# A change to a kernel

A Trainium2 kernel in raw Bass. Each change is traced through the code before it is run; then its result is given, and at the end why.

## The inputs

From the reference program:

~~~python
kernel_name = 'mk_adaln_d2_jaxref_r8_ff32f7'
~~~

The reference program's inputs, by name, type and shape:

~~~text
L0_attn_x: float32 [1, 1024, 512]
L0_attn_Wq: float32 [512, 512]
L0_attn_Wk: float32 [128, 512]
L0_attn_Wv: float32 [128, 512]
L0_attn_Wo: float32 [512, 512]
L0_ffn_gate_w: float32 [512, 8]
L0_ffn_up_w: float32 [512, 1024]
L0_ffn_down_w: float32 [1024, 512]
L0_ffn_fc1_w: float32 [512, 256]
L0_ffn_fc2_w: float32 [256, 512]
L0_ffn_expert_w: float32 [256, 256]
L0_ffn_ln_gamma: float32 [512]
L0_ffn_ln_beta: float32 [512]
L0_c: float32 [1, 512]
L0_wmod: float32 [512, 3072]
L1_attn_w_down: float32 [128, 512]
L1_attn_b_down: float32 [128]
L1_attn_w_up: float32 [512, 128]
L1_attn_b_up: float32 [512]
L1_attn_gate1: float32 []
L1_attn_hy_in_w: float32 [552, 128]
L1_attn_hy_conv_w: float32 [288, 1, 7]
L1_attn_hy_conv_b: float32 [288]
L1_attn_hy_dt_bias: float32 [4]
L1_attn_hy_A_log: float32 [4]
L1_attn_hy_D: float32 [4]
L1_attn_hy_fcD_w: float32 [4, 256]
L1_attn_hy_norm_w: float32 [256]
L1_attn_hy_out_w: float32 [128, 256]
L1_ffn_w1: float32 [1376, 512]
L1_ffn_w3: float32 [1376, 512]
L1_ffn_w2: float32 [512, 1376]
L1_ffn_lora_A1: float32 [16, 512]
L1_ffn_lora_B1: float32 [1376, 16]
L1_ffn_lora_A3: float32 [16, 512]
L1_ffn_lora_B3: float32 [1376, 16]
L1_ffn_lora_A2: float32 [16, 1376]
L1_ffn_lora_B2: float32 [512, 16]
L1_c: float32 [1, 512]
L1_wmod: float32 [512, 3072]
~~~

## The kernel

This version passes the check below. Parts that the changes do not touch are left out, as marked.

~~~python
from contextlib import ExitStack
import concourse.bass as bass
from concourse import mybir
F32 = mybir.dt.float32
F32R = mybir.dt.float32r
I32 = mybir.dt.int32
BF16 = mybir.dt.bfloat16
ALU = mybir.AluOpType
ACT = mybir.ActivationFunctionType
AXX = mybir.AxisListType.X
P = 128
T = 1024
D = 512
NT = T // P
KC = D // P
# ... lines 16 to 18 left out
EPS = 1e-5
NEG = -3.0e38
HID0, LAT, NE = 1024, 256, 8
# ... lines 22 to 30 left out
HT_W, ACT_W, WR_W = 0, 8192, 8192 + 22528
X_B = SB0 + 4 * AR_WORDS
XN_B = X_B + 16384
RAW_B = XN_B + 8192
FULL_B = RAW_B + 8192
# ... lines 36 to 38 left out
WR_B = SB0 + 4 * WR_W
# ... lines 40 to 42 left out
        self.at = {}
    def add(self, name):
        assert name not in self.at, name
        self.at[name] = (self.n, 0)
# ... lines 47 to 51 left out
    def before(self, name, turn=0):
        base, per = self.at[name]
        return base + turn * per if per else base
class Banks:
    def __init__(self):
        self.count = [0] * 8
        self.at = {}
        self.next = 0
    def add(self, name, bank=None):
# ... lines 61 to 64 left out
        self.at[name] = (bank, self.count[bank], 0)
# ... lines 66 to 75 left out
        for b in range(8):
            self.count[b] = start[b] + turns * per[b]
# ... lines 78 to 94 stand in the diff
W2_PIECES = (HC1 + 1) // 2
W2_AHEAD = 4
def plan():
    banks, pieces, prods = Banks(), Order(), Order()
# ... lines 99 to 108 left out
        banks.add(name, bank=b)
    banks.attn = list(banks.count)
    banks.add("modT")
    for hf in range(2):
        for c in range(KC):
            banks.add(("aT", hf, c))
    def turned(L, hf):
        for c in range(KC):
            banks.add(("ln", L, hf, c))
# ... lines 118 to 121 left out
    for hf in range(2):
# ... lines 123 to 129 left out
    for hf in range(2):
# ... lines 131 to 137 left out
    for kind, y, hf in MIXER:
# ... lines 139 to 153 left out
        elif kind == "scale":
            banks.add(("rbc", y, hf))
        elif kind == "lora":
            for c in range(2):
# ... lines 158 to 176 stand in the diff
    for k in range(W2_AHEAD):
        banks.add(("lora2", k))
    for hf in range(2):
        banks.add(("h1", "E", 0, hf))
# ... lines 181 to 207 left out
    for hf in range(2):
# ... lines 209 to 211 left out
    for hf in range(2):
# ... lines 213 to 242 left out
FILL = (("v", 1), ("q", 1, 0), ("q", 1, 1), ("q", 2, 0), ("q", 2, 1))
# ... lines 244 to 295 left out
def adaln_two_blocks(nc, a, out):
    banks, pieces, prods = plan()
    with ExitStack() as ctx:
        cursor = [MISC_B]
        def at(name, shape, dt, offset=None):
            if offset is None:
                offset = cursor[0]
                size = 4 if dt in (F32, F32R) else 2
                for n in shape[1:]:
                    size *= n
                cursor[0] += (size + 31) // 32 * 32
            return nc.alloc_sbuf_tensor_at(name, shape, dt, offset=offset)
        def sem(name):
            return ctx.enter_context(nc.semaphore(name))
# ... lines 310 to 320 left out
        K = 256
        hT = [ar(HT_W, KC, T), ar(HT_W + KC * T, KC, T)]
        x = at("x", [P, NT, D], F32, X_B)
        xnb = at("xnb", [P, 4, D], F32, XN_B)
        raw = at("raw", [P, 2, 1024], F32, RAW_B)
        full = at("full", [P, 2, D], F32, FULL_B)
# ... lines 327 to 365 left out
        Wg = [ar(ACT_W + 60 * K, KC, NE), ar(ACT_W + 60 * K + 32, KC, NE)]
# ... lines 367 to 378 left out
        dg = at("dg", [P, 4, P], F32, WR_B + 8 * 1024)
# ... lines 380 to 386 left out
        Wuo = at("Wuo", [P, D], F32, WR_B + 12 * 1024)
        rt = at("rt", [P, NT, D], F32, WR_B + 16 * 1024)
        Abc = at("Abc", [P, D], F32, WR_B + 32 * 1024)
        Bbc = at("Bbc", [P, D], F32, WR_B + 34 * 1024)
        t36 = at("t36", [P, D], F32, WR_B + 36 * 1024)
        t38 = at("t38", [P, D], F32, WR_B + 38 * 1024)
        gT = [ar(ACT_W, HC1, T), ar(ACT_W + 44 * K, HC1, T)]
        W13 = [[ar(WR_W + 16 * K * 0 + (8 * s) * K, 2, KC, P), ar(WR_W + (8 * s + 4) * K, 2, KC, P)] for s in range(2)]
# ... lines 395 to 405 left out
        modc = at("modc", [P, 40], F32)
# ... lines 407 to 416 stand in the diff
        ymv = at("ymv", [P, 2, 2], F32)
# ... lines 418 to 429 left out
        C_C, C_G, C_BD, C_CW, C_CB, C_D, C_NW = 0, 8, 9, 10, 12, 14, 16
        ps = ctx.enter_context(nc.psum_tensor("ps", [P, 8, 512], F32))
# ... lines 432 to 435 left out
        full_b = [sem(f"bank{b}_full") for b in range(8)]
        read_b = [sem(f"bank{b}_read") for b in range(8)]
        raw_in = [sem(f"raw{s}_loaded") for s in range(2)]
        piece_done, piece_scaled = sem("piece_split"), sem("piece_scaled")
# ... lines 440 to 443 left out
                                                    ("cols_loaded", "ident_loaded", "mask_loaded"))
# ... lines 445 to 450 stand in the diff
        q_part, k_lo, q_lo = sem("first_query_part_ready"), sem("first_key_lo_ready"), sem("first_query_lo_ready")
# ... lines 452 to 474 left out
        pr_first, pr_hi, pr_lo = sem("factor_ready"), sem("product_hi_ready"), sem("product_lo_ready")
        y_var, y_rstd, x_mlp = sem("mlp_variance_ready"), sem("mlp_rstd_ready"), sem("x_after_mlp_ready")
        ab_in, ab_ready, rn_ready, xb_ready, r_ready = (
            sem("mixer_rows_loaded"), sem("mixer_rows_ready"), sem("mixer_rest_centred"),
            sem("mixer_rest_shifted"), sem("mixer_rest_ready"))
        yz_ready, sq_ready, ho_ready = sem("yz_ready"), sem("yz_squared"), sem("hydra_out_ready")
        eps_ready, hor_ready = sem("eps_ready"), sem("hydra_out_copied")
        ms_ready, mr_ready, dg_ready = sem("mean_squares_ready"), sem("inverse_rms_ready"), sem("inverse_rms_diagonal_ready")
# ... lines 483 to 487 left out
        dve_c, act_c, pool_c = sem("vector_chain"), sem("scalar_chain"), sem("gpsimd_chain")
        def filled(eng, job, turn=0):
            b, n = banks.get(job, turn)
            eng.wait_ge(full_b[b], n + 1)
            return b
        def evacuated(eng, job, turn=0):
            b, n = banks.get(job, turn)
            eng.wait_ge(read_b[b], n + 1)
        def bank_of(eng, job, turn=0):
            b, n = banks.get(job, turn)
            if not (isinstance(n, int) and n == 0):
                eng.wait_ge(read_b[b], n)
            return b
        def piece_slot(name):
            return pieces.at[name][0] % 2
        def raw_loaded(eng, name, turn=0):
            base, per = pieces.at[name]
            eng.wait_ge(raw_in[base % 2], 16 * (base // 2 + 1) + (8 * per * turn if per else 0))
# ... lines 506 to 512 stand in the diff
            eng.wait_ge(ln_lo_g, 2 * split_turn(L, hf) + 2)
        class Chain:
            def __init__(self, eng, s):
                self.eng, self.s, self.n, self.turn = eng, s, 0, None
            def link(self, ins):
                ins.then_inc(self.s, 1)
                self.n += 1
                if self.turn is None:
                    self.eng.wait_ge(self.s, self.n)
                else:
                    self.eng.wait_ge(self.s, self.turn * self.per + self.n)
# ... lines 524 to 540 left out
        def _(sp):
# ... lines 542 to 642 left out
            sp.dma_start(Abc[:, :], row(5)).then_inc(ab_in, 16)
            sp.dma_start(Bbc[:, :], row(4)).then_inc(ab_in, 16)
            sp.dma_start(t36[:, :], row(6)).then_inc(ab_in, 16)
            sp.dma_start(t38[:, :], rowin("bup")).then_inc(ab_in, 16)
            load_piece("hout", a["hout"], 2 * P)
# ... lines 648 to 654 stand in the diff
            for part, n in Q_ROWS:
                sp.dma_start(Ast[R * r:R * (r + n), :], lora_parts[part, :, 0:2432].unsqueeze(0).to_broadcast([n, R, 2432]))\
# ... lines 657 to 665 left out
            sp.wait_ge(r_ready, NT)
# ... lines 667 to 678 left out
        def _(pe):
            def mm(outp, lhs, rhs, start, stop):
                return nc.tensor.matmul(outp, lhs, rhs, start=start, stop=stop, skip_group_check=True)
            def mm3(outp, lhs, rhs, start, stop):
                mm(outp, lhs[0], rhs[0], start, False)
                mm(outp, lhs[0], rhs[1], False, False)
                return mm(outp, lhs[1], rhs[0], False, stop)
            def hilo(pair, f):
                return f(pair[0]), f(pair[1])
            def ln_turn(L, hf):
                pe.wait_ge(ln_xn, 8 * L + 4 * hf + 4)
                for c in range(KC):
                    b = bank_of(pe, ("ln", L, hf, c))
                    for t in range(4):
                        last = nc.tensor.transpose(ps[:, b, t * P:(t + 1) * P], xnb[:, t, c * P:(c + 1) * P],
                                                   ident[:, :])
                    last.then_inc(full_b[b], 1)
# ... lines 696 to 701 stand in the diff
                pe.wait_ge(wm0_in[kc], 16)
                for q in range(4):
                    last = mm(ps[32 * q:32 * q + 32, b, 0:256], sc32[:, kc, :, :].rearrange("p l m -> p (l m)"), wm0[:, kc, 256 * q:256 * q + 256],
                              kc == 0, kc == KC - 1)
            last.then_inc(full_b[b], 1)
# ... lines 707 to 711 left out
            last.then_inc(full_b[b], 1)
# ... lines 713 to 741 left out
            def s_unit(h, s):
                slot = s % 2
# ... lines 744 to 827 left out
            for s in range(NS):
# ... lines 829 to 831 left out
                if s < 2 * len(FILL):
                    job, half = FILL[s // 2], range(2 * (s % 2), 2 * (s % 2) + 2)
# ... lines 834 to 858 left out
            for hf in range(2):
                for c in range(KC):
# ... lines 861 to 863 left out
                    last.then_inc(full_b[b], 1)
            weights(pe, ("wo", 1))
            for t in range(NT):
# ... lines 867 to 870 left out
                for kc in range(KC):
                    last = mm3(ps[:, b, :], hilo(aTr, lambda h: h[:, kc, tl(t)]), hilo(Wo, lambda w: w[:, kc, :]),
                               kc == 0, kc == KC - 1)
                last.then_inc(full_b[b], 1)
# ... lines 875 to 887 stand in the diff
                        last = mm3(ps[:, b, :], hilo(Wf1, lambda w: w[:, m, kc, :]),
                                   hilo(hT, lambda h: h[:, kc, tok[hf]]), kc == 0, kc == KC - 1)
                    last.then_inc(full_b[b], 1)
# ... lines 891 to 897 left out
            last.then_inc(full_b[b], 1)
# ... lines 899 to 938 left out
            def lora(name, c, turn=0):
# ... lines 940 to 946 left out
            for kind, y, hf in MIXER:
# ... lines 948 to 974 left out
                elif kind == "out":
# ... lines 976 to 986 left out
                    last.then_inc(full_b[b], 1)
                elif kind == "scale":
                    pe.wait_ge(dg_ready, 2 * y + hf + 1)
                    b = bank_of(pe, ("rbc", y, hf))
                    mm(ps[:, b, :], ones[:, :], dg[:, :, :].rearrange("p t n -> p (t n)"), True, True)\
                        .then_inc(full_b[b], 1)
                elif kind == "lora":
                    pe.wait_ge(lst_in, 16 * 9)
# ... lines 995 to 1012 stand in the diff
                        last.then_inc(full_b[b], 1)
            def lora2(c):
# ... lines 1015 to 1026 stand in the diff
                lora(("L", 0), 2 * i + 3, i)
                gated(("L", 0), ("w13", "even"), 0, turn=i)
                lora(("L", 1), 2 * i + 4, i)
                gated(("L", 1), ("w13", "L", 0), 1, turn=i)
# ... lines 1031 to 1033 left out
            def down(q, c, t):
                b = bank_of(pe, ("down", q, t)) if c == 0 else banks.get(("down", q, t))[0]
                last = mm3(ps[:, b, :], hilo(gT, lambda h: h[:, c, tl(4 * q + t)]), W2[c], c == 0, c == HC1 - 1)
                if c == HC1 - 1:
                    last.then_inc(full_b[b], 1)
# ... lines 1039 to 1051 left out
                    down(1, c, t)
        @block.scalar
# ... lines 1054 to 1067 stand in the diff
                    .then_inc(read_b[b], 1)
            def ln_second(hf, c):
                b = filled(act, ("ln", 2, hf, c))
                A(h2T[:, c, tok[hf]], ps[:, b, :], ACT.Identity, scale=modc[:, 20 + c:21 + c], bias=modc[:, 16 + c:17 + c])\
                    .then_inc(read_b[b], 1)
            def split_hi(job, dst):
                b = filled(act, job)
                A(dst, ps[:, b, :], ACT.Copy).then_inc(sp_hi, 1)
            tok = [slice(0, HALF), slice(HALF, T)]
            act.wait_ge(c_in, 16)
            A(sce[:, :], cols[:, 0:9], ACT.Exp, scale=-1.0).then_inc(c_exp, 1)
# ... lines 1079 to 1133 left out
            def head_body(n):
                for k in range(NTU):
# ... lines 1136 to 1140 left out
                    A(pr[:, k % PRING, :], ps[:, 4 + k % 2, :], ACT.Exp, scale=float(DH) ** -0.5).then_inc(exp_done, 1)
# ... lines 1142 to 1145 left out
                for c in range(KC):
                    split_hi(("aT", hf, c), aTr[0][:, c, tok[hf]])
# ... lines 1148 to 1154 stand in the diff
                    split_hi(("fc1", hf, m), lat[0][:, m, tok[hf]])
            def relu_unit(i, j, hf):
                name = ("up", j, hf)
                s = prods.at[name][0] % 2
                b = filled(act, name, i)
                A(full[:, s, :], ps[:, b, :], ACT.Relu).then_inc(pr_first, 1)
                evacuated(act, name, i)
                A(u[0][:, bass.ds(2 * i + j, 1), tok[hf]].rearrange("p o n -> p (o n)"), xnb[:, s, :], ACT.Copy)\
                    .then_inc(pr_hi, 1)
# ... lines 1164 to 1184 left out
            for t in range(NT):
# ... lines 1186 to 1191 left out
                A(full[:, t % 2, :], ps[:, b, :], ACT.Copy, scale=s2[:, t:t + 1]).then_inc(read_b[b], 1)
# ... lines 1193 to 1196 left out
            def squares(y, hf):
                for m in range(2):
                    act.wait_ge(yz_ready, 4 * y + 2 * hf + m + 1)
                    if y == 1:
# ... lines 1201 to 1207 stand in the diff
                elif kind == "mid":
                    b = filled(act, ("mid", hf))
                    A(midf[:, tok[hf]], ps[:, b, :], ACT.Gelu, bias=cols[:, C_BD:C_BD + 1]).then_inc(read_b[b], 1)
                elif kind == "in":
                    if y == 1:
                        act.wait_ge(yz_ready, 2 * hf + 2)
                    for m in range(2):
                        b = filled(act, ("xs", y, hf, m))
                        A(xs[:, m, tok[hf]], ps[:, b, :], ACT.Silu, scale=cols[:, C_CW + m:C_CW + m + 1],
                          bias=cols[:, C_CB + m:C_CB + m + 1]).then_inc(read_b[b], 1)
# ... lines 1218 to 1222 left out
                elif kind == "out":
                    b = filled(act, ("hout", y, hf))
                    if y == 0:
                        A(hor[:, tok[hf]], ps[:, b, :], ACT.Copy).then_inc(read_b[b], 1)
                    else:
                        act.wait_ge(ho_ready, hf + 1)
                        A(hor[:, tok[hf]], ps[:, b, :], ACT.Copy, scale=alf[:, 1:2]).then_inc(read_b[b], 1)
# ... lines 1230 to 1232 left out
                    if 2 * y + hf:
                        act.wait_ge(mr_ready, 2 * y + hf)
# ... lines 1235 to 1260 stand in the diff
            gate_unit(0, ("F", 1), 1, (1,))
            with act.Fori(0, HC1 // 2 - 1) as i:
                w13_hi(("w13", "L", 0), 1, ("lora3", "L", 0), i)
                gate_unit(i, ("L", 0), 2 * i + 2)
                w13_hi(("w13", "L", 1), 0, ("lora3", "L", 1), i)
                gate_unit(i, ("L", 1), 2 * i + 3)
            def w2_hi(c):
                act.wait_ge(w2_scaled, c + 1)
                A(W2[c][0], raw[:, piece_slot(("w2", c // 2)), D * (c % 2):D * (c % 2) + D], ACT.Copy).then_inc(w_hi, 1)
# ... lines 1270 to 1278 left out
        def _(dve):
            V = nc.vector
            chain = Chain(dve, dve_c)
            link = chain.link
            tok = [slice(0, HALF), slice(HALF, T)]
            def ln_stat(hf, t):
                chain.tick(V.bn_stats(st[:, t, :], x[:, 4 * hf + t, :]))
            def ln_finish(L, hf):
                chain.wait()
                for t in range(4):
                    ins = V.bn_aggr(mv[:, hf, t, :], st[:, t, :])
# ... lines 1290 to 1296 stand in the diff
                    before = divmod(2 * L + hf - 1, 2)
                    if before[0] in SPLIT_LNS:
                        ln_split(dve, *before)
                    else:
                        filled(dve, ("ln", *before, KC - 1))
# ... lines 1302 to 1316 stand in the diff
                V.tensor_tensor(dst, ps[:, b, :], hi.bitcast(F32), ALU.subtract).then_inc(read_b[b], 1)
            def floor_gate(v, tmp):
                link(V.tensor_scalar(tmp, v, 0.0, 2.0, ALU.is_ge, ALU.mult))
                link(V.scalar_tensor_tensor(out=v, in0=v, scalar=-1.0, in1=v, op0=ALU.mult, op1=ALU.max))
# ... lines 1321 to 1323 left out
            V.memset(mh[:, :], -0.5).then_inc(consts, 1)
            V.memset(eps[:, :], EPS).then_inc(eps_ready, 1)
# ... lines 1326 to 1399 left out
            def s_unit(h, s):
                i, g0, heads, kh = SUNITS[s]
                slot = s % 2
# ... lines 1403 to 1474 left out
            def add_x(job, t, other):
                b = filled(dve, job)
                V.tensor_tensor(x[:, t, :], ps[:, b, :], other, ALU.add).then_inc(read_b[b], 1)
                return job
            for t in range(NT):
# ... lines 1480 to 1483 left out
                if t % 4 == 3:
                    evacuated(dve, ("wo", t))
                    ln_stat(t // 4, 3)
                    ln_finish(1, t // 4)
                if t == 3:
# ... lines 1489 to 1499 stand in the diff
            b = filled(dve, "gateT")
            for t in range(NT):
                ins = V.max(top[:, t, :], ps[:, b, NE * t:NE * t + NE])
            ins.then_inc(read_b[b], 1)
# ... lines 1504 to 1508 left out
            V.tensor_tensor(gg[:, :], gg[:, :], gb0[:, :], ALU.mult).then_inc(gg_ready, 1)
# ... lines 1510 to 1559 left out
            def merge(piece, jobs, turn=0):
                s = raw_loaded(dve, piece, turn)
                for which, job in enumerate(jobs):
                    b = filled(dve, job, turn)
                    r = raw[:, s, 512 * which:512 * which + 512]
                    V.scalar_tensor_tensor(out=r, in0=ps[:, b, :], scalar=2.0, in1=r, op0=ALU.mult, op1=ALU.add)\
                        .then_inc(read_b[b], 1)
            def centred(t):
                V.scalar_tensor_tensor(out=rt[:, t, :], in0=x[:, t, :], scalar=mv[:, t // 4, t % 4, 0:1], in1=Abc[:, :],
                                       op0=ALU.subtract, op1=ALU.mult).then_inc(rn_ready, 1)
            def rest(t):
# ... lines 1571 to 1589 stand in the diff
                        n = 4 * y + 2 * hf + m
                        b = filled(dve, ("fd", y, hf, m))
                        if y:
                            dve.wait_ge(sq_ready, n - 3)
                        V.scalar_tensor_tensor(out=yz[:, m, tok[hf]], in0=ps[:, b, :], scalar=cols[:, C_D + m:C_D + m + 1],
                                               in1=xs[:, m, tok[hf]], op0=ALU.add, op1=ALU.mult).then_inc(read_b[b], 1)
# ... lines 1596 to 1602 left out
                elif kind == "dg":
# ... lines 1604 to 1606 left out
                    V.tensor_tensor(dg[:, :, :], ident[:, :].unsqueeze(1).to_broadcast([P, 4, P]),
                                    hrs[:, :].unsqueeze(2).to_broadcast([P, 4, P]), ALU.mult).then_inc(dg_ready, 1)
                elif kind == "scale":
# ... lines 1610 to 1612 left out
                    if y == 0:
                        V.tensor_tensor(o, ps[:, b, :], hor[:, tok[hf]], ALU.mult).then_inc(ho_ready, 1)
                        dve.wait_ge(ho_ready, hf + 1)
                        nc.vector.sem_inc(read_b[b], 1)
                    else:
                        filled(dve, ("z", 1, hf, 1))
                        V.tensor_tensor(o, ps[:, b, :], hor[:, tok[hf]], ALU.mult).then_inc(read_b[b], 1)
# ... lines 1620 to 1644 stand in the diff
                    k = prods.before(pn, i)
                    s = prods.at[pn][0] % 2
                    evacuated(dve, ("h1", *name, hf), i)
                    b = filled(dve, ("h3", *name, hf), i)
                    V.tensor_tensor(xnb[:, s, :], ps[:, b, :], full[:, s, :], ALU.mult).then_inc(read_b[b], 1)
                    dve.wait_ge(pr_hi, k + 1)
                    V.tensor_tensor(gT[1][:, bass.ds(c, 1), tok[hf]].rearrange("p o n -> p (o n)"), xnb[:, s, :],
                                    gT[0][:, bass.ds(c, 1), tok[hf]].rearrange("p o n -> p (o n)").bitcast(F32),
                                    ALU.subtract).then_inc(pr_lo, 1)
# ... lines 1654 to 1682 left out
        def _(pool):
            chain = Chain(pool, pool_c)
            link = chain.link
# ... lines 1686 to 1688 left out
            def split(name, n, hi, lo, turn=0, loaded=False, last=True, at=0):
# ... lines 1690 to 1695 left out
                ins = nc.gpsimd.tensor_tensor(lo, r, hi.bitcast(F32), ALU.subtract)
                if last:
                    ins.then_inc(piece_done, 1)
            count = nc.gpsimd.alloc_register("count_waited_for")
            def wait_before(sem_, value):
                if isinstance(value, int):
                    pool.wait_ge(sem_, value)
                else:
                    nc.gpsimd.reg_add(count, value, 0)
                    pool.wait_ge(consts, 1)
# ... lines 1706 to 1717 stand in the diff
                nc.gpsimd.tensor_tensor(rsw[:, n, :], rsw[:, n, :], sinb[:, tok[n // 2]], ALU.mult).then_inc(rope_sin, 1)
            def key_lo(hf):
# ... lines 1720 to 1748 left out
            def weighing(h):
# ... lines 1750 to 1755 left out
                for l, (n0, n1) in enumerate(((0, split_at), (split_at, MODW))):
                    if n0 == n1:
                        continue
                    for kc in range(KC):
# ... lines 1760 to 1762 left out
                        if kc:
                            ins = nc.gpsimd.tensor_tensor(wsum[:, n0:n1], wsum[:, n0:n1], to, ALU.add)
# ... lines 1765 to 1806 left out
            for j in range(KC):
                k, half = divmod(j, 2)
# ... lines 1809 to 1857 left out
            def rest(t):
                pool.wait_ge(rn_ready, t + 1)
                nc.gpsimd.tensor_tensor(x[:, t, :], x[:, t, :], Bbc[:, :], ALU.add).then_inc(xb_ready, 1)
            def w13_lo(slot, name, k):
                pool.wait_ge(w_hi, k + 1)
                nc.gpsimd.tensor_tensor(W13[slot][1].rearrange("p a b c -> p (a b c)"), raw[:, piece_slot(name), :],
                                        W13[slot][0].rearrange("p a b c -> p (a b c)").bitcast(F32),
                                        ALU.subtract).then_inc(piece_done, 1)
# ... lines 1866 to 1872 left out
            ins.then_inc(piece_done, 1)
            for kind, y, hf in MIXER_POOL:
                if kind == "out":
                    pool.wait_ge(ms_ready, 2 * y + hf + 1)
# ... lines 1877 to 1898 stand in the diff
                w13_lo(1, ("w13", "L", 0), 2 * i + 3)
                w13_lo(0, ("w13", "L", 1), 2 * i + 4)
            for c in range(HC1):
                pool.wait_ge(w_hi, HC1 + c + 1)
                ins = nc.gpsimd.tensor_tensor(W2[c][1], raw[:, piece_slot(("w2", c // 2)), D * (c % 2):D * (c % 2) + D],
                                              W2[c][0].bitcast(F32), ALU.subtract)
                if c % 2 or c == HC1 - 1:
                    ins.then_inc(piece_done, 1)
# ... lines 1907 to 1919 left out
def _layout(np, i):
# ... lines 1921 to 1935 left out
    rest = np.concatenate([m0[:, 1024:], m1], axis=1)
# ... lines 1937 to 1986 left out
~~~

## The check

Each version is built for the chip and then run in the instruction-level simulator with its race detector on. The run must end, and the outputs must be finite and agree with the reference within bounds. A version can fail by a data race, a semaphore race, a deadlock, NaN or inf, wrong values, a read of memory that it has not written, or a refusal by the build. The simulator fills memory that was never written with NaN and refuses most reads of bytes that still belong to an earlier tile.

## Change 1, to the kernel above

~~~diff
--- before.py
+++ after.py
@@ -78,17 +78,19 @@
     def get(self, name, turn=0):
         b, c, per = self.at[name]
         return b, (c + turn * per if per else c)
-MIXER = [("mid", 0, 0), ("in", 0, 0), ("ln", 0, 1), ("mid", 0, 1), ("fd", 0, 0), ("in", 0, 1),
-         ("out", 0, 0), ("dg", 0, 0), ("scale", 0, 0), ("fd", 0, 1), ("in", 1, 0), ("out", 0, 1), ("dg", 0, 1),
-         ("rest", 0, 0), ("scale", 0, 1), ("fd", 1, 0), ("in", 1, 1), ("out", 1, 0), ("dg", 1, 0), ("rest", 0, 1),
-         ("scale", 1, 0), ("fd", 1, 1), ("up", 1, 0), ("out", 1, 1), ("dg", 1, 1), ("lora", 1, 1), ("scale", 1, 1),
-         ("up", 1, 1)]
-MIXER_POOL = list(MIXER)
-for k in range(1, len(MIXER)):
-    if MIXER[k][0] == "out" and MIXER[k - 1][0] == "in":
-        MIXER_POOL[k - 1], MIXER_POOL[k] = MIXER[k], MIXER[k - 1]
-MIXER_POOL.remove(("out", 1, 1))
-MIXER_POOL.insert(MIXER_POOL.index(("up", 1, 0)), ("out", 1, 1))
+MIXER = [("mid", 0, 0), ("in", 0, 0), ("fd", 0, 0), ("ln", 0, 1), ("mid", 0, 1), ("out", 0, 0), ("in", 0, 1),
+         ("scale", 0, 0), ("fd", 0, 1), ("in", 1, 0), ("out", 0, 1), ("fd", 1, 0), ("scale", 0, 1), ("in", 1, 1),
+         ("lora", 0, 0), ("out", 1, 0), ("fd", 1, 1), ("scale", 1, 0), ("out", 1, 1), ("up", 0, 0), ("scale", 1, 1),
+         ("up", 0, 1), ("up", 1, 0), ("up", 1, 1)]
+MIXER_ACT = [("mid", 0, 0), ("in", 0, 0), ("ln", 0, 1), ("fd", 0, 0), ("mid", 0, 1), ("out", 0, 0), ("in", 0, 1),
+             ("fd", 0, 1), ("in", 1, 0), ("out", 0, 1), ("fd", 1, 0), ("in", 1, 1), ("out", 1, 0), ("w13", 0, 0),
+             ("fd", 1, 1), ("out", 1, 1)]
+MIXER_DVE = [("fd", 0, 0), ("rows", 0, 0), ("dg", 0, 0), ("scale", 0, 0), ("fd", 0, 1), ("centred", 0, 0), ("dg", 0, 1),
+             ("fd", 1, 0), ("scale", 0, 1), ("centred", 0, 1), ("merge", 0, 0), ("dg", 1, 0), ("rest", 0, 0),
+             ("fd", 1, 1), ("scale", 1, 0), ("rest", 0, 1), ("dg", 1, 1), ("up", 0, 0), ("scale", 1, 1), ("up", 0, 1),
+             ("up", 1, 0), ("up", 1, 1)]
+MIXER_POOL = [("out", 0, 0), ("wup", 0, 0), ("out", 0, 1), ("shift", 0, 0), ("out", 1, 0), ("shift", 1, 1),
+              ("w13", 0, 0), ("out", 1, 1)]
 SPLIT_LNS = (1, 3)
 def split_turn(L, hf):
     return 2 * SPLIT_LNS.index(L) + hf
@@ -158,19 +160,18 @@
                 banks.add(("lora", "F", c))
                 banks.add(("lora3", "F", c))
         elif kind == "up":
-            if hf:
-                turned(3, 0)
-            for t in range(4 * hf, 4 * hf + 4):
+            for t in (4 * y + 2 * hf, 4 * y + 2 * hf + 1):
                 banks.add(("wup", t))
+    turned(3, 0)
     for hf in range(2):
         for j in range(2):
             if (hf, j) == (1, 1):
                 banks.add(("lora", "F", 2))
                 banks.add(("lora3", "F", 2))
             banks.add(("h1", "F", j, hf))
+            if (hf, j) == (0, 0):
+                turned(3, 1)
             banks.add(("h3", "F", j, hf))
-        if hf == 0:
-            turned(3, 1)
     banks.loop([x for j in range(2) for x in
                 [("lora", "L", j), ("lora3", "L", j), ("h1", "L", j, 0), ("h3", "L", j, 0),
                  ("h1", "L", j, 1), ("h3", "L", j, 1)]], HC1 // 2 - 1)
@@ -407,10 +408,12 @@
         mod0c = at("mod0c", [P, 8], F32)
         st = at("st", [P, 4, 6], F32)
         mv = at("mv", [P, 2, 4, 2], F32)
-        ve = at("ve", [P, 4], F32)
+        ve = at("ve", [P, 2, 4], F32)
         rs = at("rs", [P, 2, 4], F32)
         mh = at("mh", [P, 4], F32)
         hms = at("hms", [P, 4], F32)
+        nmean = at("nmean", [P, 2, 4], F32)
+        nb = at("nb", [P, 2, 4], F32)
         eps = at("eps", [P, 1], F32)
         hrs = at("hrs", [P, 4], F32)
         yst = at("yst", [P, 2, 6], F32)
@@ -445,6 +448,7 @@
         consts = sem("consts_ready")
         c_exp, c_silu, maxp_init = sem("exp_c_ready"), sem("silu_c_ready"), sem("maxima_initialised")
         ln_var, ln_rstd, ln_xn = sem("ln_variance_ready"), sem("ln_rstd_ready"), sem("ln_tile_normalised")
+        ln_nb, rows_ready = sem("ln_minus_mean_rstd_ready"), sem("mixer_rows_scaled")
         ln_hi, ln_lo_v, ln_lo_g = sem("ln_hi_ready"), sem("ln_lo_by_vector"), sem("ln_lo_by_gpsimd")
         rope_sw, rope_sin, rope_q = sem("rope_swapped"), sem("rope_sin_applied"), sem("rope_done")
         part_h, part_r, part_m = (sem(f"first_key_part_{n}_ready") for n in "hrm")
@@ -506,7 +510,9 @@
             return base % 2
         def weights(eng, name, turn=0):
             eng.wait_ge(piece_done, pieces.before(name, turn) + 1)
-        def turned_chunk(c):
+        def turned_chunk(L, hf, c):
+            if L == 3:
+                return rt[:, 4 * hf + c, :]
             return full[:, c, :] if c < 2 else xnb[:, c, :]
         def ln_split(eng, L, hf):
             eng.wait_ge(ln_lo_v, 2 * split_turn(L, hf) + 2)
@@ -648,7 +654,6 @@
             load_piece("wup", a["wup"], D)
             load_piece(("w13", 0), a["w13"][0], 1024)
             sp.wait_ge(lpart_out, 48)
-            filled(sp, ("z", 1, 1, 1))
             weights(sp, "wup")
             lora_parts = lscr.rearrange("q (r n) -> q r n", r=R)
             r = 0
@@ -696,6 +701,16 @@
             tok = [slice(0, HALF), slice(HALF, T)]
             def tl(t):
                 return slice(t * P, (t + 1) * P)
+            def first_after_ln(L, hf, outp, w):
+                turn = split_turn(L, hf)
+                for kc in range(KC):
+                    pe.wait_ge(ln_hi, 4 * turn + kc + 1)
+                    mm(outp, w[0][:, kc, :], hT[0][:, kc, tok[hf]], kc == 0, False)
+                    mm(outp, w[1][:, kc, :], hT[0][:, kc, tok[hf]], False, False)
+                for kc in range(KC):
+                    pe.wait_ge(ln_lo_v if kc % 2 else ln_lo_g, 2 * turn + kc // 2 + 1)
+                    last = mm(outp, w[0][:, kc, :], hT[1][:, kc, tok[hf]], False, kc == KC - 1)
+                return last
             pe.wait_ge(c_silu, 1)
             b = bank_of(pe, "mod0")
             for kc in range(KC):
@@ -875,13 +890,9 @@
                 if t == 5:
                     ln_turn(1, 0)
             for hf in range(2):
-                ln_split(pe, 1, hf)
                 weights(pe, "gate")
                 b = bank_of(pe, ("gate", hf))
-                for kc in range(KC):
-                    last = mm3(ps[0:NE, b, :], hilo(Wg, lambda w: w[:, kc, :]), hilo(hT, lambda h: h[:, kc, tok[hf]]),
-                               kc == 0, kc == KC - 1)
-                last.then_inc(full_b[b], 1)
+                first_after_ln(1, hf, ps[0:NE, b, :], Wg).then_inc(full_b[b], 1)
                 for m in range(2):
                     b = bank_of(pe, ("fc1", hf, m))
                     for kc in range(KC):
@@ -995,18 +1006,20 @@
                     for c in range(2):
                         lora(("F", c), c)
                 elif kind == "up":
-                    if hf:
-                        ln_turn(3, 0)
                     weights(pe, "wup")
-                    pe.wait_ge(ho_ready, 2 + hf + 1)
-                    for t in range(4 * hf, 4 * hf + 4):
+                    pe.wait_ge(ho_ready, 2 + y + 1)
+                    for t in (4 * y + 2 * hf, 4 * y + 2 * hf + 1):
                         b = bank_of(pe, ("wup", t))
                         mm(ps[:, b, :], hof[:, tl(t)], Wuo[:, :], True, True).then_inc(full_b[b], 1)
-            def gated(name, piece, slot, halves=(0, 1), turn=0):
+            def gated(name, piece, slot, halves=(0, 1), turn=0, fresh=False, whiches=(0, 1)):
                 weights(pe, piece, turn)
                 for hf in halves:
-                    for which, kind in enumerate(("h1", "h3")):
+                    for which in whiches:
+                        kind = ("h1", "h3")[which]
                         b = bank_of(pe, (kind, *name, hf), turn)
+                        if fresh and which == 0:
+                            first_after_ln(3, hf, ps[:, b, :], [w[:, 0, :, :] for w in W13[slot]]).then_inc(full_b[b], 1)
+                            continue
                         for kc in range(KC):
                             last = mm3(ps[:, b, :], hilo(W13[slot], lambda w: w[:, which, kc, :]),
                                        hilo(hT, lambda h: h[:, kc, tok[hf]]), kc == 0, kc == KC - 1)
@@ -1015,12 +1028,12 @@
                 b = bank_of(pe, ("lora2", c))
                 mm(ps[:, b, :], Ast[:, 1024 + c * P:1024 + (c + 1) * P], Bst[:, 2 * HC1 * P:2 * HC1 * P + D], True, True)\
                     .then_inc(full_b[b], 1)
-            ln_split(pe, 3, 0)
-            gated(("F", 0), ("w13", 0), 0, (0,))
+            ln_turn(3, 0)
+            gated(("F", 0), ("w13", 0), 0, (0,), fresh=True, whiches=(0,))
+            ln_turn(3, 1)
+            gated(("F", 0), ("w13", 0), 0, (0,), whiches=(1,))
             gated(("F", 1), ("w13", 1), 1, (0,))
-            ln_turn(3, 1)
-            ln_split(pe, 3, 1)
-            gated(("F", 0), ("w13", 0), 0, (1,))
+            gated(("F", 0), ("w13", 0), 0, (1,), fresh=True)
             lora(("F", 2), 2)
             gated(("F", 1), ("w13", 1), 1, (1,))
             with pe.Fori(0, HC1 // 2 - 1) as i:
@@ -1054,14 +1067,9 @@
         def _(act):
             A = nc.scalar.activation
             chain = Chain(act, act_c)
-            def ln_full(L, hf, c, scale, bias):
+            def ln_full_hi(L, hf, c, scale, bias):
                 b = filled(act, ("ln", L, hf, c))
-                half = 2 * L + hf
-                if c >= 2:
-                    filled(act, ("ln", L, hf, KC - 1))
-                elif (L, hf) in ((1, 1), (3, 1)):
-                    act.wait_ge(ln_lo_v if c % 2 else ln_lo_g, 2 * split_turn(L, 0) + 1 - 2 * (hf == 0))
-                A(turned_chunk(c), ps[:, b, :], ACT.Identity, scale=scale, bias=bias).then_inc(read_b[b], 1)
+                A(hT[0][:, c, tok[hf]], ps[:, b, :], ACT.Identity, scale=scale, bias=bias).then_inc(ln_hi, 1)
             def ln_first(hf, c):
                 b = filled(act, ("ln", 0, hf, c))
                 A(h0T[:, c, tok[hf]], ps[:, b, :], ACT.Identity, scale=mod0c[:, 4 + c:5 + c], bias=mod0c[:, c:c + 1])\
@@ -1148,7 +1156,7 @@
             evacuated(act, "modT")
             for hf in range(2):
                 for c in range(KC):
-                    ln_full(1, hf, c, modc[:, 8 + c:9 + c], modc[:, 4 + c:5 + c])
+                    ln_full_hi(1, hf, c, modc[:, 8 + c:9 + c], modc[:, 4 + c:5 + c])
                 b = filled(act, ("gate", hf))
                 A(lg[:, tok[hf]], ps[0:NE, b, :], ACT.Copy).then_inc(read_b[b], 1)
                 for m in range(2):
@@ -1201,7 +1209,7 @@
                         filled(act, ("ssq", 0, hf))
                     A(sq[:, m, tok[hf]], yz[:, m, tok[hf]], ACT.Square, scale=DIN ** -0.5).then_inc(sq_ready, 1)
             act.wait_ge(eps_ready, 1)
-            for kind, y, hf in MIXER:
+            for kind, y, hf in MIXER_ACT:
                 if kind == "ln":
                     for c in range(KC):
                         ln_second(1, c)
@@ -1235,26 +1243,37 @@
                     A(hms[:, :], ps[:, b, 0:4], ACT.Identity, bias=eps[:, 0:1]).then_inc(ms_ready, 1)
                     act.wait_ge(ms_ready, 2 * y + hf + 1)
                     nc.scalar.sem_inc(read_b[b], 1)
-                elif kind == "up" and hf == 1:
-                    filled(act, ("hout", 1, 1))
+                elif kind == "w13":
                     w13_hi(("w13", 0), 0, ("lora3", "F", 0))
-                    for c in range(KC):
-                        ln_full(3, 0, c, modc[:, 32 + c:33 + c], modc[:, 28 + c:29 + c])
+            def ln_norm(hf):
+                act.wait_ge(ln_nb, hf + 1)
+                filled(act, ("ln", 3, 0, KC - 1) if hf else ("ln", 2, 1, KC - 1))
+                for t in range(4):
+                    A(xnb[:, t, :], x[:, 4 * hf + t, :], ACT.Identity, scale=rs[:, hf, t:t + 1], bias=nb[:, hf, t:t + 1])\
+                        .then_inc(ln_xn, 1)
+            def gate_first(i, name, hf):
+                s = prods.at[("g", *name, hf)][0] % 2
+                b = filled(act, ("h1", *name, hf), i)
+                A(full[:, s, :], ps[:, b, :], ACT.Silu).then_inc(read_b[b], 1)
+            def gate_hi(i, name, c, hf):
+                s = prods.at[("g", *name, hf)][0] % 2
+                evacuated(act, ("h3", *name, hf), i)
+                A(gT[0][:, bass.ds(c, 1), tok[hf]].rearrange("p o n -> p (o n)"), xnb[:, s, :], ACT.Copy)\
+                    .then_inc(pr_hi, 1)
             def gate_unit(i, name, c, halves=(0, 1)):
                 for hf in halves:
-                    pn = ("g", *name, hf)
-                    s = prods.at[pn][0] % 2
-                    b = filled(act, ("h1", *name, hf), i)
-                    A(full[:, s, :], ps[:, b, :], ACT.Silu).then_inc(read_b[b], 1)
-                    evacuated(act, ("h3", *name, hf), i)
-                    A(gT[0][:, bass.ds(c, 1), tok[hf]].rearrange("p o n -> p (o n)"), xnb[:, s, :], ACT.Copy)\
-                        .then_inc(pr_hi, 1)
+                    gate_first(i, name, hf)
+                    gate_hi(i, name, c, hf)
+            ln_norm(0)
             filled(act, ("wup", NT - 1))
             w13_hi(("w13", 1), 1, ("lora3", "F", 1))
             for c in range(KC):
-                ln_full(3, 1, c, modc[:, 32 + c:33 + c], modc[:, 28 + c:29 + c])
-            ln_split(act, 3, 1)
-            gate_unit(0, ("F", 0), 0, (0,))
+                ln_full_hi(3, 0, c, modc[:, 32 + c:33 + c], modc[:, 28 + c:29 + c])
+            ln_norm(1)
+            gate_first(0, ("F", 0), 0)
+            for c in range(KC):
+                ln_full_hi(3, 1, c, modc[:, 32 + c:33 + c], modc[:, 28 + c:29 + c])
+            gate_hi(0, ("F", 0), 0, 0)
             gate_unit(0, ("F", 1), 1, (0,))
             gate_unit(0, ("F", 0), 0, (1,))
             w13_hi(("w13", 2), 0, ("lora3", "F", 2))
@@ -1290,7 +1309,9 @@
                     if t < 3:
                         chain.tick(ins)
                 link(ins)
-                V.tensor_scalar(ve[:, :], mv[:, hf, :, 1], EPS, None, ALU.add).then_inc(ln_var, 1)
+                if L == 3:
+                    link(V.tensor_scalar(nmean[:, hf, :], mv[:, hf, :, 0], -1.0, None, ALU.mult))
+                V.tensor_scalar(ve[:, hf, :], mv[:, hf, :, 1], EPS, None, ALU.add).then_inc(ln_var, 1)
             def ln_norm(L, hf, tiles=range(4)):
                 dve.wait_ge(ln_rstd, 2 * L + hf + 1)
                 if 2 * L + hf:
@@ -1302,15 +1323,22 @@
                 for t in tiles:
                     V.tensor_scalar(xnb[:, t, :], x[:, 4 * hf + t, :], mv[:, hf, t, 0:1], rs[:, hf, t:t + 1],
                                     ALU.subtract, ALU.mult).then_inc(ln_xn, 1)
-            def ln_hi_(L, hf):
+            def ln_full(L, hf):
+                scale, bias = (8, 4) if L == 1 else (32, 28)
+                turn = split_turn(L, hf)
                 for c in range(KC):
-                    n = 4 * split_turn(L, hf) + c
+                    dve.wait_ge(ln_hi, 4 * turn + c + 1)
+                    b = banks.get(("ln", L, hf, c))[0]
+                    if L == 1 and c >= 2:
+                        filled(dve, ("ln", L, hf, KC - 1))
+                    elif L == 1 and c == 0 and hf:
+                        dve.wait_ge(ln_lo_g, 2 * turn - 1)
+                    V.tensor_scalar(turned_chunk(L, hf, c), ps[:, b, :], modc[:, scale + c:scale + c + 1],
+                                    modc[:, bias + c:bias + c + 1], ALU.mult, ALU.add).then_inc(read_b[b], 1)
+                for c in range(1, KC, 2):
                     evacuated(dve, ("ln", L, hf, c))
-                    V.tensor_copy(hT[0][:, c, tok[hf]], turned_chunk(c)).then_inc(ln_hi, 1)
-                    if c % 2:
-                        dve.wait_ge(ln_hi, n + 1)
-                        V.tensor_tensor(hT[1][:, c, tok[hf]], turned_chunk(c), hT[0][:, c, tok[hf]].bitcast(F32),
-                                        ALU.subtract).then_inc(ln_lo_v, 1)
+                    V.tensor_tensor(hT[1][:, c, tok[hf]], turned_chunk(L, hf, c), hT[0][:, c, tok[hf]].bitcast(F32),
+                                    ALU.subtract).then_inc(ln_lo_v, 1)
             def split_lo(order_n, job, hi, dst):
                 dve.wait_ge(sp_hi, order_n + 1)
                 b = banks.get(job)[0]
@@ -1489,11 +1517,11 @@
                     dve.wait_ge(lpart_out, 48)
                     ln_norm(1, 0)
                 if t == 5:
-                    ln_hi_(1, 0)
+                    ln_full(1, 0)
             ln_norm(1, 1)
             for hf in range(2):
                 if hf:
-                    ln_hi_(1, 1)
+                    ln_full(1, 1)
                 for m in range(2):
                     split_lo(n, ("fc1", hf, m), lat[0][:, m, tok[hf]], lat[1][:, m, tok[hf]])
                     n += 1
@@ -1571,19 +1599,17 @@
                 dve.wait_ge(xb_ready, t + 1)
                 V.scalar_tensor_tensor(out=x[:, t, :], in0=rt[:, t, :], scalar=rs[:, t // 4, t % 4:t % 4 + 1],
                                        in1=x[:, t, :], op0=ALU.mult, op1=ALU.add).then_inc(r_ready, 1)
-            for kind, y, hf in MIXER:
-                if kind == "in" and (y, hf) == (0, 0):
+            for kind, y, hf in MIXER_DVE:
+                if kind == "rows":
                     dve.wait_ge(ab_in, 64)
                     link(floor_gate(t36[:, :], rb[:, :]))
-                elif kind == "in" and (y, hf) == (0, 1):
-                    for t in range(4, NT):
-                        centred(t)
-                elif kind == "ln":
                     link(V.tensor_tensor(Bbc[:, :], Bbc[:, :], t38[:, :], ALU.add))
                     link(V.tensor_tensor(Bbc[:, :], Bbc[:, :], t36[:, :], ALU.mult))
-                    link(V.scalar_tensor_tensor(out=Abc[:, :], in0=Abc[:, :], scalar=1.0, in1=t36[:, :], op0=ALU.add,
-                                                op1=ALU.mult))
-                    for t in range(4):
+                    V.scalar_tensor_tensor(out=Abc[:, :], in0=Abc[:, :], scalar=1.0, in1=t36[:, :], op0=ALU.add,
+                                           op1=ALU.mult).then_inc(rows_ready, 1)
+                elif kind == "centred":
+                    dve.wait_ge(rows_ready, 1)
+                    for t in range(4 * hf, 4 * hf + 4):
                         centred(t)
                 elif kind == "fd":
                     for m in range(2):
@@ -1620,25 +1646,21 @@
                         evacuated(dve, ("rbc", y, hf))
                         V.scalar_tensor_tensor(out=o, in0=midf[:, tok[hf]], scalar=alf[:, 0:1], in1=o,
                                                op0=ALU.mult, op1=ALU.add).then_inc(ho_ready, 1)
-                elif kind == "lora":
+                elif kind == "merge":
                     for c in range(2):
                         merge(("w13", c), [("lora", "F", c), ("lora3", "F", c)])
-                    ln_norm(3, 0)
                 elif kind == "up":
-                    if hf:
-                        ln_hi_(3, 0)
-                    for t in range(4 * hf, 4 * hf + 4):
-                        if hf == 0:
-                            dve.wait_ge(r_ready, t + 1)
+                    for t in (4 * y + 2 * hf, 4 * y + 2 * hf + 1):
                         add_x(("wup", t), t, x[:, t, :])
                         if t % 4:
                             evacuated(dve, ("wup", t - 1))
-                            ln_stat(hf, t % 4 - 1)
-                    evacuated(dve, ("wup", t))
-                    ln_stat(hf, 3)
-                    ln_finish(3, hf)
-            ln_norm(3, 1)
-            ln_hi_(3, 1)
+                            ln_stat(y, t % 4 - 1)
+                    if hf:
+                        evacuated(dve, ("wup", t))
+                        ln_stat(y, 3)
+                        ln_finish(3, y)
+            ln_full(3, 0)
+            ln_full(3, 1)
             def gate_unit(i, name, c, halves=(0, 1)):
                 for hf in halves:
                     pn = ("g", *name, hf)
@@ -1706,12 +1728,16 @@
                     pool.wait_ge(sem_, count)
             def rstd(L, hf):
                 pool.wait_ge(ln_var, 2 * L + hf + 1)
-                nc.gpsimd.tensor_tensor(rs[:, hf, :], ve[:, :], mh[:, :], ALU.pow).then_inc(ln_rstd, 1)
+                root = nc.gpsimd.tensor_tensor(rs[:, hf, :], ve[:, hf, :], mh[:, :], ALU.pow)
+                if L < 3:
+                    root.then_inc(ln_rstd, 1)
+                else:
+                    link(root)
+                    nc.gpsimd.tensor_tensor(nb[:, hf, :], nmean[:, hf, :], rs[:, hf, :], ALU.mult).then_inc(ln_nb, 1)
             def ln_lo_(L, hf):
                 for c in range(0, KC, 2):
-                    n = 4 * split_turn(L, hf) + c
-                    pool.wait_ge(ln_hi, n + 1)
-                    nc.gpsimd.tensor_tensor(hT[1][:, c, tok[hf]], turned_chunk(c), hT[0][:, c, tok[hf]].bitcast(F32),
+                    evacuated(pool, ("ln", L, hf, c))
+                    nc.gpsimd.tensor_tensor(hT[1][:, c, tok[hf]], turned_chunk(L, hf, c), hT[0][:, c, tok[hf]].bitcast(F32),
                                             ALU.subtract).then_inc(ln_lo_g, 1)
             def sines(n):
                 pool.wait_ge(rope_sw, n + 1)
@@ -1877,22 +1903,21 @@
                     if 2 * y + hf:
                         pool.wait_ge(dg_ready, 2 * y + hf)
                     nc.gpsimd.tensor_tensor(hrs[:, :], hms[:, :], mh[:, :], ALU.pow).then_inc(mr_ready, 1)
-                elif kind == "in":
-                    if y == 0:
-                        for t in ((4, 5) if hf else range(4)):
-                            rest(t)
-                    elif hf == 0:
-                        for t in range(6, 8):
-                            rest(t)
-                        raw_loaded(pool, "wup")
-                        nc.gpsimd.tensor_tensor(Wuo[:, :], raw[:, piece_slot("wup"), 0:D], t36[:, :], ALU.mult)\
-                            .then_inc(piece_done, 1)
-                elif kind == "up":
-                    if hf:
-                        w13_lo(0, ("w13", 0), 0)
-                        ln_lo_(3, 0)
-                        w13_lo(1, ("w13", 1), 1)
-                    rstd(3, hf)
+                elif kind == "shift":
+                    pool.wait_ge(dg_ready, 2 + y)
+                    for t in range(4 * hf, 4 * hf + 4):
+                        rest(t)
+                elif kind == "wup":
+                    raw_loaded(pool, "wup")
+                    pool.wait_ge(rows_ready, 1)
+                    nc.gpsimd.tensor_tensor(Wuo[:, :], raw[:, piece_slot("wup"), 0:D], t36[:, :], ALU.mult)\
+                        .then_inc(piece_done, 1)
+                elif kind == "w13":
+                    w13_lo(0, ("w13", 0), 0)
+            rstd(3, 0)
+            rstd(3, 1)
+            ln_lo_(3, 0)
+            w13_lo(1, ("w13", 1), 1)
             ln_lo_(3, 1)
             w13_lo(0, ("w13", 2), 2)
             with pool.Fori(0, HC1 // 2 - 1) as i:
~~~

### Trace

1. Hunks in order.
 - `MIXER` is reordered and split into `MIXER_ACT`, `MIXER_DVE`, `MIXER_POOL`. `plan()` moves `turned(3,0)` after all "up" entries and `turned(3,1)` between h1 and h3 of ("F",0), half 0.
 - `ve` grows to [P,2,4]. `nmean`, `nb`, `ln_nb` and `rows_ready` are new. `turned_chunk` uses `rt` for L=3.
 - SP drops `filled(sp, ("z",1,1,1))` before the `Ast` loads.
 - PE gains `first_after_ln`; `gate` and `gated` change; "up" handles two tiles per entry.
 - ACT writes `hT[0]` straight from PSUM, normalises LN 3, and does `w13_hi(("w13",0),...)` earlier without `filled(act, ("hout",1,1))`.
 - DVE `ln_full` rebuilds the fp32 chunk and the odd lows. Its rows, centred, merge, rest and up work is reordered, and `r_ready` waits go.
 - Pool writes `nb`; `ln_lo_` waits on evacuation; shift, wup and w13 are reordered.

2. Does the PE bank order match the plan? The plan gives ln(3,0) c0..3, h1(F,0,0), ln(3,1) c0..3, h3(F,0,0), h1/h3(F,1,0), h1/h3(F,0,1), lora and lora3 F2, h1/h3(F,1,1). PE issues `ln_turn(3,0)`, `gated(..., whiches=(0,))`, `ln_turn(3,1)`, `whiches=(1,)`, F1 half 0, F0 half 1, `lora(("F",2),2)`, F1 half 1. The orders are equal. "up" tiles are 0,1 / 2,3 / 4,5 / 6,7 in both.

3. Mixer deadlock, first part. ACT out(0,0) raises ms_ready to 1, Pool raises mr_ready to 1, DVE dg(0,0) raises dg_ready to 1, and PE scale(0,0) runs. ACT reaches out(0,0) after fd(0,0), whose yz comes from DVE fd(0,0), its first entry. PE does fd(0,0) before ln and ACT does ln before fd; ACT in(0,0) precedes both, so PE is not held.

4. Middle part. DVE merge waits for PE lora, which sits after in(1,1). Before it DVE needs fd(1,0) and scale(0,1), both earlier on PE. Merge frees ACT "w13". Pool out(1,0) needs dg_ready 2 and ms_ready 3, giving mr_ready 3. DVE dg(1,0) gives dg_ready 3, and Pool `shift` (1,1) waits 2+1=3. Pool shift(0,0) waits 2 and supplies xb_ready 1..4, and (1,1) supplies 5..8, before DVE rest needs them. Pool w13 waits w_hi 1, which ACT gives before out(1,1). No cycle. Merge now precedes rest, so the load of ("w13",1) must not stand behind `sp.wait_ge(r_ready, NT)`. That load is on lines left out.

5. Last part. PE "up" waits ho_ready 3 for tiles 0..3 and 4 for tiles 4..7. y=0 supplies 2 and scale(1,0), scale(1,1) the rest. DVE dg(1,1) precedes up(0,0), so PE scale(1,1) is reachable.

6. Does dropping `dve.wait_ge(r_ready, t+1)` leave x read too early on DVE? The Trainium skill says back-to-back same-engine read-after-write is unsafe. Rest 0..3 precede scale(1,0), whose ho_ready 3 is what PE waits for before wup 0..3, and DVE waits on those fills. Rest 4..7 precede scale(1,1), ho_ready 4, then wup 4..7. Each add is ordered through a later DVE increment.

7. Statistics. t=1 does stat 0 after wup 0; t=2,3 do stats 1,2; the tail does 3. `ln_finish(3,y)` links the aggregates and `nmean`, then `ve` raises ln_var to 7, then 8. Pool writes rs, links, writes nb, and ln_nb becomes 1, 2. ACT waits those. Old rs readers (rest) precede ln_var 7, and centred reads mv before the new aggregates.

8. ln_xn stands at 24 after L=2, and ACT adds four per half: 28 and 32, matching `8 * L + 4 * hf + 4`. xnb is free at half 0 by ("ln",2,1,3) and at half 1 by ("ln",3,0,3). DVE's product into xnb waits on h3(F,0,0), issued after `ln_turn(3,1)`.

9. Two readers of one PSUM bank? ACT increments ln_hi after its read, and DVE waits `4*turn+c+1` before its own: 1..4, 5..8, 9..12, 13..16. DVE alone increments read_b, once per job, as the counts need. That keeps ACT and DVE reads apart, a collision the skill's PSUM page describes even for two reads.

10. L=1 scratch. Chunks 2,3 in xnb wait for the last transpose. At half 1, chunk 0 waits ln_lo_g 1, Pool's read of full[0]. full[1], read by DVE itself, and the xnb lows of half 0 are covered by `ln_norm(1,1)`, whose branch on the previous LN uses `ln_split`. modc reaches DVE through ACT's modT wait and ln_hi.

11. `first_after_ln`: turn 2 waits ln_hi 9..12, ln_lo_g 5 and 6, ln_lo_v 5 and 6; all three products are formed, with start only at kc 0. Later h3 reads stand behind these waits. ln(3,1) may reuse a bank of ln(3,0), which DVE `ln_full(3,0)` frees without needing h1. ACT `ln_norm(1)` precedes `gate_first`, so PE gets 32.

12. rt reuse. DVE rest reads rt, then DVE overwrites it in `ln_full(3,...)`. rt spans WR_B+16K..32K, while W13 ends at 16K, so they do not overlap. The placement of W2 and any SP write there after r_ready are on lines left out.

13. W13[1] hi covers dg, and its lo covers Wuo at +12K. ACT waits for wup 7, after the last scale on PE, and Pool follows w_hi. That closes.

14. W13[0] is WR_B+0..8K and is now written after out(1,0), before hout(1,1). The printed dg begins at +8K and Wuo at +12K; no printed tensor of the mixer lies below 8K. The removed hout wait was already implied by ACT's earlier out(1,1). Other placements are left out.

15. `Ast` now loads once wup is scaled, before z(1,1,1). It cannot share the gT area used in the loop; its address is left out. No printed line shows an alias.

16. Rows: every link in "rows" waits, the last op gives rows_ready, and centred and Pool wup wait on it. piece_done order stays wup, w13 0, w13 1.

17. Forecast: the visible counters, banks and engine orders agree. The riskiest visible access is DVE adding wup into x without r_ready, closed by ho_ready 3 and 4. The leftover risk is a race through the unseen addresses of Ast or of weights under W13[0]; the printed lines point to a pass.

Verdict before the run: it passes the check (chance of passing: 66 in 100).

### Result

The version passed the check. It also gave the right result on a Trainium2 chip.

## Why change 1 passed

A near version failed with a data race:

~~~text
RaceCondition: Single-core race (core 0)
WRITE(ve_131) without proper synchronization with prior op READ(ve_131) which is Pool instruction #250, but this WRITE is only synchronized with Pool instructions through #249.
Prior Instruction I-7716 :  PL TensorTensor wait:S[ln_variance_ready]>=7 out=[dt.float32@rs_132_set:[[8, 128], [1, 4]]] in=[dt.float32@ve_131_set:[[4, 128], [1, 4]], dt.float32@mh_133_set:[[4, 128], [1, 4]]] op=AluOpType.pow  update:S[gpsimd_chain]++1
[cut]
~~~

From that version to this one:

~~~diff
--- before.py
+++ after.py
@@ -409,5 +409,5 @@
         st = at("st", [P, 4, 6], F32)
         mv = at("mv", [P, 2, 4, 2], F32)
-        ve = at("ve", [P, 4], F32)
+        ve = at("ve", [P, 2, 4], F32)
         rs = at("rs", [P, 2, 4], F32)
         mh = at("mh", [P, 4], F32)
@@ -1312,5 +1312,5 @@
                 if L == 3:
                     link(V.tensor_scalar(nmean[:, hf, :], mv[:, hf, :, 0], -1.0, None, ALU.mult))
-                V.tensor_scalar(ve[:, :], mv[:, hf, :, 1], EPS, None, ALU.add).then_inc(ln_var, 1)
+                V.tensor_scalar(ve[:, hf, :], mv[:, hf, :, 1], EPS, None, ALU.add).then_inc(ln_var, 1)
             def ln_norm(L, hf, tiles=range(4)):
                 dve.wait_ge(ln_rstd, 2 * L + hf + 1)
@@ -1729,5 +1729,5 @@
             def rstd(L, hf):
                 pool.wait_ge(ln_var, 2 * L + hf + 1)
-                root = nc.gpsimd.tensor_tensor(rs[:, hf, :], ve[:, :], mh[:, :], ALU.pow)
+                root = nc.gpsimd.tensor_tensor(rs[:, hf, :], ve[:, hf, :], mh[:, :], ALU.pow)
                 if L < 3:
                     root.then_inc(ln_rstd, 1)
~~~

The easiest place to break is `ve`. In the kernel before the change, DVE ran `ln_norm(3, 0)` between the two finishes, and its `dve.wait_ge(ln_rstd, 2 * L + hf + 1)` (value 7) made Pool's read complete before `ln_finish(3, 1)` wrote `ve` again. The change moves that normalisation to ACT, which waits on `ln_nb`, so DVE no longer waits for Pool between the two finishes. DVE's waits on the wup fills, and PE's waits on `ho_ready` before them, do not follow `rstd(3, 0)`.

The near version kept `ve` as `[P, 4]`. Its message names Pool #250: wait `S[ln_variance_ready]>=7`, `pow`, update of `gpsimd_chain`. That is `rstd(3, 0)` reading `ve`. The WRITE is synchronised only through #249. The part of the message shown does not print the writer, but `ln_finish` holds the only printed write of `ve`, and its only call after `ln_finish(3, 0)` is DVE's `ln_finish(3, 1)`.

Here `ve` is `[P, 2, 4]` and both sides index `ve[:, hf, :]`, so the second finish writes other bytes. Each half's previous reader, at L=2, is covered by DVE's `ln_norm` waits of 5 and 6 on `ln_rstd`. The deciding rule, from the message and the code, is that an overwrite on another engine must be ordered after the last read. This version passed the simulator and gave the right result on the chip; a chip result for the near version is not run.

The trace in hindsight. The forecast was right. Steps 2 to 9 and 11 carried it: bank order, `dg_ready`, `ho_ready`, `ln_xn` and `ln_hi` counts recount as written. The decisive buffer was missed: step 7 follows `nmean`, `rs` and `nb` but never asks whether DVE may overwrite `ve` before Pool reads it, and step 1 only lists its growth.

Step 14's "already implied by ACT's earlier out(1,1)" is true of the order before the change and gives no cover in the changed one: in `MIXER_ACT`, `("w13", 0, 0)` stands before `("out", 1, 1)`.

Steps 4, 12, 14 and 15 rest on left-out lines. The pass settles for the checker the doubts about the load order, the reuse of `rt`, the memory under `W13[0]` and the address of `Ast`.

To carry over. When a normalisation moves from the engine that writes a small statistics buffer to another engine, check whether the wait that went with it was also what ordered the next overwrite of that buffer after its reader.
